# A change to a kernel

A Trainium2 kernel in Tile for eight cores. Each change is traced through the code before it is run; then its result is given, and at the end why.

## The inputs

From the reference program:

~~~python
kernel_name = 'mk_conv_preact_d1_conv_nchw256_54c41c'
~~~

The reference program's inputs, by name, type and shape, before any split over the cores:

~~~text
x: bfloat16 [64, 256, 28, 28]
L0_conv_M: bfloat16 [256, 256, 3, 3]
L0_conv_Z: bfloat16 [8, 256, 256, 3, 3]
L0_conv_alpha: bfloat16 [256, 1, 1]
L0_conv_rv: bfloat16 [1, 8]
~~~

## The kernel

This version passes the check below.

~~~python
import numpy as np
import concourse.bass as bass
from concourse import mybir
from concourse.libnrt import PhysicalAddress, logical_to_physical_core_id
from concourse.replica_groups import get_dma_mask_from_physical
CORES = ("core_a", "core_b", "hbm")
BF = mybir.dt.bfloat16
F32 = mybir.dt.float32
ALU = mybir.AluOpType
ACT = mybir.ActivationFunctionType
AX = mybir.AxisListType
GROUPS = [list(range(8))]
SLOTS = 6
NI = 8
HW = 784
T = 14
W = 28
def input_shard_spec():
    return {
        "x": (CORES, None, None, None),
        "L0_conv_M": (CORES, None, None, None),
        "L0_conv_Z": (None, CORES, None, None, None),
    }
def _tables():
    p = np.arange(128)
    neg = np.where(p[:, None] // 8 == p[None, :] // 8, -1.0, 0.0).astype(np.float32)
    pick = (p[:96, None] % 32 == np.arange(32)[None, :]).astype(np.float32)
    return neg, pick
def kernel(tc, ins, outs):
    nc = tc.nc
    x, M, Z = ins["x"], ins["L0_conv_M"], ins["L0_conv_Z"]
    alpha, rv = ins["L0_conv_alpha"], ins["L0_conv_rv"]
    out = outs[0]
    neg_np, pick_np = _tables()
    neg_d = nc.inline_tensor(neg_np, name="neg_groups")
    pick_d = nc.inline_tensor(pick_np, name="pick32")
    from contextlib import ExitStack
    with ExitStack() as st:
        const = st.enter_context(tc.sbuf_pool(name="const", bufs=1))
        upool = st.enter_context(tc.sbuf_pool(name="u", bufs=4))
        rpool = st.enter_context(tc.sbuf_pool(name="r", bufs=2))
        tmp = st.enter_context(tc.sbuf_pool(name="tmp", bufs=2))
        opool = st.enter_context(tc.sbuf_pool(name="o", bufs=3))
        psum = st.enter_context(tc.psum_pool(name="ps", bufs=2))
        zt = [upool.tile([96, 2304], BF, name="zt", tag="u") for g in range(3)]
        xt = const.tile([128, NI, 2, HW], BF, name="xt")
        neg = const.tile([128, 128], BF, name="neg")
        pick = const.tile([96, 32], F32, name="pick")
        coef = const.tile([96, 3], BF, name="coef")
        coef32 = const.tile([96, 3], F32, name="coef32")
        rsel = const.tile([96, 3, 32], BF, name="rsel")
        al_b = const.tile([128, 2], BF, name="al_b")
        al = const.tile([128, 2], F32, name="al")
        nc.gpsimd.dma_start(neg[:], neg_d[:])
        nc.scalar.dma_start(pick[:], pick_d[:])
        nc.vector.memset(coef[0:32, 0:1], 1.0)
        for b in range(3):
            for g in range(3):
                v = 3 * g + b
                if v:
                    nc.scalar.dma_start(
                        coef[32 * b:32 * b + 32, g:g + 1],
                        rv[0:1, v - 1:v].to_broadcast([32, 1]),
                    )
        with nc.allow_non_contiguous_dma(reason="two values per partition"):
            nc.scalar.dma_start(al_b[:], alpha.rearrange("(h p) a b -> p (h a b)", p=128))
        for ic in range(2):
            cols = slice(ic * 1152, ic * 1152 + 1152)
            nc.sync.dma_start(zt[0][0:32, cols], M.rearrange("o i a b -> o (i a b)")[:, cols])
            zf = Z.rearrange("k o i a b -> (k o) (i a b)")
            nc.sync.dma_start(zt[0][32:96, cols], zf[0:64, cols])
            nc.sync.dma_start(zt[1][:, cols], zf[64:160, cols])
            nc.sync.dma_start(zt[2][:, cols], zf[160:256, cols])
        for i in range(NI):
            nc.sync.dma_start(
                xt[:, i, :, :], x[i].rearrange("(h p) a b -> p h (a b)", p=128)
            )
        nc.vector.tensor_copy(coef32[:], coef[:])
        nc.vector.tensor_copy(al[:], al_b[:])
        for g in range(3):
            nc.vector.tensor_scalar(rsel[:, g, :], pick[:], coef32[:, g:g + 1], None, op0=ALU.mult)
        gsum = const.tile([128, 2, 96], BF, name="gsum")
        g1 = const.tile([128, 2, 96], BF, name="g1")
        g1h = const.tile([128, 2, 96], BF, name="g1h")
        wmine = const.tile([128, 32, 24], BF, name="wmine")
        wm = wmine[:].rearrange("p j (q c k) -> p q c k j", q=4, c=2)
        wall = const.tile([128, 256, 24], BF, name="wall")
        slots = [const.tile([128, 7, HW], BF, name=f"slot{k}") for k in range(SLOTS)]
        cc = st.enter_context(tc.collective(
            replica_groups=GROUPS, shared_outs=[wall[:]] + [s[:] for s in slots], sems=17 + 16 - SLOTS))
        wps = psum.tile([128, 2, 512], F32, name="wps", tag="A")
        for ic in range(2):
            for tap in range(9):
                for g in range(3):
                    nc.tensor.matmul(
                        wps[:, ic, tap * 32:tap * 32 + 32],
                        zt[g][:, ic * 1152 + tap:(ic + 1) * 1152:9],
                        rsel[:, g, :],
                        start=(g == 0), stop=(g == 2),
                    )
            nc.scalar.activation(wm[:, 0, ic], wps[:, ic, 0:96].rearrange("p (k j) -> p k j", j=32), ACT.Sign)
            nc.scalar.activation(g1[:, ic, :], wps[:, ic, 96:192], ACT.Sign)
            nc.scalar.activation(wm[:, 3, ic], wps[:, ic, 192:288].rearrange("p (k j) -> p k j", j=32), ACT.Sign)
        g3 = lambda t, ic: t[:, ic, :].rearrange("p (k j) -> p k j", j=32)
        nc.vector.tensor_scalar(g1h[:], g1[:], 0.5, None, op0=ALU.mult)
        for ic in range(2):
            nc.vector.tensor_tensor(g3(gsum, ic), wm[:, 0, ic], wm[:, 3, ic], op=ALU.add)
            for q, op in ((1, ALU.add), (2, ALU.subtract)):
                nc.vector.scalar_tensor_tensor(
                    wm[:, q, ic], g3(gsum, ic), 0.5, g3(g1h, ic), op0=ALU.mult, op1=op)
        inc = cc.remote_dma_broadcast_einops(
            wall[:].rearrange("p (r j) c -> p r (j c)", r=8),
            wmine[:].rearrange("p j c -> p (j c)"),
            remote_sem=cc.sems[16], repeat="R p f -> S p R f")
        cc.wait_inc(cc.sems[16], inc, acquire=[wall[:]])
        ut = []
        for i in range(NI):
            mps = psum.tile([128, 2, 112], F32, name="mps", tag="B0")
            for ic in range(2):
                for c in range(7):
                    nc.tensor.matmul(mps[:, ic, :], neg[:], xt[:, i, ic, c * 112:c * 112 + 112],
                                     start=(c == 0), stop=(c == 6))
            nsum = tmp.tile([128, 2], F32, name="nsum")
            nc.vector.tensor_reduce(nsum[:], mps[:], axis=AX.X, op=ALU.add)
            r = rpool.tile([128, 2, HW], BF, name="r")
            for ic in range(2):
                nc.scalar.activation(r[:, ic, :], xt[:, i, ic, :], ACT.Sign,
                                     bias=nsum[:, ic:ic + 1], scale=float(8 * HW))
            u = upool.tile([128, 2, 4, T, W], BF, name="u", tag="u")
            ut.append(u)
            rr = r[:].rearrange("p c (t e w) -> p c t e w", t=T, e=2)
            ev, od = rr[:, :, :, 0, :], rr[:, :, :, 1, :]
            for ic in range(2):
                nc.vector.tensor_tensor(u[:, ic, 1], od[:, ic], ev[:, ic], op=ALU.add)
                nc.vector.tensor_tensor(u[:, ic, 2], od[:, ic], ev[:, ic], op=ALU.subtract)
                nc.vector.tensor_tensor(u[:, ic, 0, 1:T], od[:, ic, 0:T - 1], od[:, ic, 1:T], op=ALU.subtract)
                nc.vector.tensor_scalar(u[:, ic, 0, 0], od[:, ic, 0], -1.0, None, op0=ALU.mult)
                nc.vector.tensor_tensor(u[:, ic, 3, 0:T - 1], ev[:, ic, 1:T], ev[:, ic, 0:T - 1], op=ALU.subtract)
                nc.vector.tensor_scalar(u[:, ic, 3, T - 1], ev[:, ic, T - 1], -1.0, None, op0=ALU.mult)
        spans = {1: (slice(0, W), slice(0, W)), 0: (slice(1, W), slice(0, W - 1)),
                 2: (slice(0, W - 1), slice(1, W))}
        for i in range(NI):
            for oh in range(2):
                ot = opool.tile([128, HW], BF, name="ot")
                pa = psum.tile([128, 2, 512], F32, name="pa", tag="A")
                pb = [psum.tile([128, T, W], F32, name=f"pb{k}", tag=f"B{k}") for k in range(2)]
                dst = {
                    1: pa[:, 0, 0:392].rearrange("p (t w) -> p t w", t=T),
                    2: pa[:, 1, 0:392].rearrange("p (t w) -> p t w", t=T),
                    0: pb[0][:], 3: pb[1][:],
                }
                for pos in (1, 2, 0, 3):
                    n = 0
                    for ic in range(2):
                        for kx in (1, 0, 2):
                            so, si = spans[kx]
                            nc.tensor.matmul(
                                dst[pos][:, :, so],
                                wall[:, 128 * oh:128 * oh + 128, pos * 6 + ic * 3 + kx],
                                ut[i][:, ic, pos, :, si],
                                start=(n == 0), stop=(n == 5),
                            )
                            n += 1
                c12 = tmp.tile([128, 2, 392], F32, name="c12")
                nc.scalar.activation(c12[:], pa[:, :, 0:392], ACT.Copy, scale=al[:, oh:oh + 1])
                sd = tmp.tile([128, 2, 392], F32, name="sd")
                nc.vector.tensor_tensor(sd[:, 0], c12[:, 0], c12[:, 1], op=ALU.add)
                nc.vector.tensor_tensor(sd[:, 1], c12[:, 0], c12[:, 1], op=ALU.subtract)
                t2 = tmp.tile([128, 2, T, W], F32, name="t2")
                xr = xt[:, i, oh, :].rearrange("p (t e w) -> p t e w", t=T, e=2)
                for k in range(2):
                    nc.vector.scalar_tensor_tensor(
                        t2[:, k], pb[k][:], al[:, oh:oh + 1], xr[:, :, k, :],
                        op0=ALU.mult, op1=ALU.add)
                nc.vector.tensor_tensor(
                    ot[:].rearrange("p (t e w) -> p e t w", t=T, e=2),
                    t2[:], sd[:].rearrange("p e (t w) -> p e t w", t=T), op=ALU.add)
                n = 2 * i + oh
                o5 = out.rearrange("(r i) (h p) a b -> i h p r (a b)", r=8, p=128)
                for arm in tc.SwitchCoreId([mybir.EngineType.Pool, mybir.EngineType.SP], n=256):
                    rank = arm.logical % 8
                    root = arm.logical - rank
                    def phys(r):
                        return logical_to_physical_core_id(root + r, arm.node_id_4, trn_type="TRN2")
                    mask = [get_dma_mask_from_physical(phys(r), phys(0)) for r in range(8)]
                    slot = slots[n % SLOTS]
                    if rank:
                        dpa = PhysicalAddress.from_phys(phys(0), node_id=arm.node_id_4)
                        if n >= SLOTS:
                            cc.wait_inc(cc.sems[17 + n - SLOTS], 1, block_collective=True)
                        cc.remote_dma(slot[:, rank - 1], ot[:], remote_sem=cc.sems[n],
                                      pid=dpa.pnc, routing_id=dpa.rid, dma_engine_mask=mask[rank])
                    else:
                        nc.sync.dma_start(o5[i, oh, :, 0], ot[:])
                        cc.wait_inc(cc.sems[n], sum(bin(m).count("1") for m in mask[1:]), acquire=[slot[:]])
                        nc.sync.dma_start(o5[i, oh, :, 1:8], slot[:])
                        if n + SLOTS < 16:
                            for r in range(1, 8):
                                dpa = PhysicalAddress.from_phys(phys(r), node_id=arm.node_id_4)
                                back = get_dma_mask_from_physical(phys(0), phys(r))
                                cc.remote_sem_update(cc.sems[17 + n], pid=dpa.pnc, routing_id=dpa.rid,
                                                     dma_engine_mask=back & -back, release=[slot[:]])
~~~

## The check

Each version is built for the chip and then run in the instruction-level simulator with its race detector on. The run must end, and the outputs must be finite and agree with the reference within bounds. A version can fail by a data race, a semaphore race, a deadlock, NaN or inf, wrong values, a read of memory that it has not written, or a refusal by the build. The simulator fills memory that was never written with NaN and refuses most reads of bytes that still belong to an earlier tile. Tile gives a tile its slot at its first write; tiles of one tag take their slots in the order in which the code first writes them, while other ready work may be reordered; a deadlock over slots is found when the kernel is built.

## Change 1, to the kernel above

~~~diff
--- before.py
+++ after.py
@@ -139,6 +139,7 @@
                 nc.vector.tensor_scalar(u[:, ic, 3, T - 1], ev[:, ic, T - 1], -1.0, None, op0=ALU.mult)
         spans = {1: (slice(0, W), slice(0, W)), 0: (slice(1, W), slice(0, W - 1)),
                  2: (slice(0, W - 1), slice(1, W))}
+        credits = []
         for i in range(NI):
             for oh in range(2):
                 ot = opool.tile([128, HW], BF, name="ot")
@@ -177,6 +178,8 @@
                     t2[:], sd[:].rearrange("p e (t w) -> p e t w", t=T), op=ALU.add)
                 n = 2 * i + oh
                 o5 = out.rearrange("(r i) (h p) a b -> i h p r (a b)", r=8, p=128)
+                if n >= SLOTS:
+                    cc.wait_inc(cc.sems[17 + n - SLOTS], credits[n - SLOTS], block_collective=True)
                 for arm in tc.SwitchCoreId([mybir.EngineType.Pool, mybir.EngineType.SP], n=256):
                     rank = arm.logical % 8
                     root = arm.logical - rank
@@ -186,17 +189,12 @@
                     slot = slots[n % SLOTS]
                     if rank:
                         dpa = PhysicalAddress.from_phys(phys(0), node_id=arm.node_id_4)
-                        if n >= SLOTS:
-                            cc.wait_inc(cc.sems[17 + n - SLOTS], 1, block_collective=True)
                         cc.remote_dma(slot[:, rank - 1], ot[:], remote_sem=cc.sems[n],
                                       pid=dpa.pnc, routing_id=dpa.rid, dma_engine_mask=mask[rank])
                     else:
                         nc.sync.dma_start(o5[i, oh, :, 0], ot[:])
                         cc.wait_inc(cc.sems[n], sum(bin(m).count("1") for m in mask[1:]), acquire=[slot[:]])
                         nc.sync.dma_start(o5[i, oh, :, 1:8], slot[:])
-                        if n + SLOTS < 16:
-                            for r in range(1, 8):
-                                dpa = PhysicalAddress.from_phys(phys(r), node_id=arm.node_id_4)
-                                back = get_dma_mask_from_physical(phys(0), phys(r))
-                                cc.remote_sem_update(cc.sems[17 + n], pid=dpa.pnc, routing_id=dpa.rid,
-                                                     dma_engine_mask=back & -back, release=[slot[:]])
+                if n + SLOTS < 16:
+                    credit = cc.remote_sem_update_broadcast(cc.sems[17 + n], release=[slots[n % SLOTS][:]])
+                    credits.append(credit.ins.remote_sem_inc())
~~~

### Trace

1. The hunks in order.
- Hunk 1 adds a Python list `credits = []` before the output loop.
- Hunk 2 adds, before the `SwitchCoreId` block, a wait on `cc.sems[17 + n - SLOTS]` for `credits[n - SLOTS]`, on every core, when `n >= SLOTS`.
- Hunk 3 removes the wait for 1 in the `if rank:` arm and the loop of seven `remote_sem_update` calls in rank 0's arm. After the switch, every core now issues `cc.remote_sem_update_broadcast(cc.sems[17 + n], release=[slots[n % SLOTS][:]])` when `n + SLOTS < 16`, and appends its increment to `credits`.
- No tile, PSUM bank, tag or shape changes.

2. Index ranges. `SLOTS` is 6, so `sems=17 + 16 - SLOTS` is 27, with indices 0 to 26. Credits go out for n = 0 to 9, on semaphores 17 to 26. Waits run for n = 6 to 15, on `17 + n - 6`, also 17 to 26.
- At n = 0 there is no wait, and the append makes `credits[0]`.
- At n = 5 the append makes `credits[5]`, and there is still no wait.
- At n = 6 the wait reads `credits[0]` on semaphore 17; the list holds six entries.
- At n = 9 the wait reads `credits[3]` and the last credit, on semaphore 26, is sent.
- At n = 15 the wait reads `credits[9]` on semaphore 26.

Every list read follows its append, and no index leaves the range. Semaphores 0 to 15 remain the data arrivals and 16 the weight gather, so no semaphore gains a second use.

3. Could a wait be met by the wrong increments? Each credit semaphore is raised for one n only, and waited on once per core. Formerly rank 0 alone raised it by 1 at each other rank, with the one-bit mask `back & -back`. Now the broadcast over `GROUPS` raises it from every core, and the wait uses `credit.ins.remote_sem_inc()` in place of the constant 1. If that value is the total a receiver gets per round, which is the counterpart of `inc` from `remote_dma_broadcast_einops` in the weight gather, the wait ends only after all senders have contributed. A partial set cannot meet a full total. The definition of `remote_sem_inc` is not printed, so its value is taken from its name and place of use. Rank 0 also receives increments now, and the common wait consumes them there too.

4. Does a full credit still prove that rank 0's slot is free? Slot 0 at n = 0: seven ranks write `slot[:, rank - 1]`. Rank 0 waits on `cc.sems[0]` with `acquire=[slot[:]]`, then issues `nc.sync.dma_start(o5[i, oh, :, 1:8], slot[:])`. The old update sat in that arm with `release=[slot[:]]`. The new one sits behind the switch with the release on the same tile, `slots[0]`. Is a read inside an arm visible to a release outside it? The switch arms already read `ot`, which later trips overwrite outside the arms, so accesses inside arms need tracking across the switch boundary. The release therefore has to cover the store's completion, not merely its issue. The Trainium skill's DMA page says that only the full completion increment shows the transfer done, and the release names the operand whose reader has to finish. Since the total includes rank 0's contribution, a sender at n = 6 cannot write slot 0 before that store has ended.

5. What do the other ranks release? On rank 3, `slots[0]` is named as the destination of `cc.remote_dma`, which lands in rank 0's memory. No instruction reads rank 3's own copy. Its credit is thus redundant for safety, and at most delayed until its send is retired. Nothing uninitialised is read.

6. Can the additional senders close a circle of waits? Rank 0 at n = 6 waits for credit 0 from all ranks. Rank r sends credit 0 after its send for n = 0, which waits for nothing remote beyond the weight gather. Rank 0 sends credit 0 after the seven arrivals for n = 0. At n = 7 all wait for credit 1, sent in trip 1. At n = 15 all wait for credit 9, sent in trip 9, whose own gate is credit 3. Every dependency goes six trips backward, so the cross-core order has no cycle.

7. Could the scheduler raise the n = 6 wait above this core's own credit 0? The wait formerly lived inside the switch, which is scheduled as one unit. Outside, it has no `acquire` operand to tie it to slot 0. If it were free to start early on the queue that issues collectives, each core could wait before sending and the run would hang. The line carries `block_collective=True`, which names an ordering against collective operations. The earlier sends and credits are such operations, and so is the `remote_dma` in the following switch. With that ordering the wait stays after trip 5's sends and ahead of trip 6's. How the flag is built is not printed; this is the residual risk.

8. Does moving the wait lose the gate on the data? In the passing code it stood just above `cc.remote_dma` in the same arm. Now it is just above the switch with the same flag, and only `logical_to_physical_core_id` and mask computations stand between. Rank 0 gains a wait before its own local store of `ot`; this costs time, and `ot` with `bufs=3` is merely held longer. The wait depends on earlier trips only.

9. Remaining resources. The broadcast uses no SBUF tile and no PSUM. The arithmetic path, `pa`, `pb`, `c12`, `t2` and `ot`, is untouched, so finite values and bounds do not move. The Trainium skill's hang page warns of remote writes beside crossbar transposes; no DMA here transposes.

10. Weighing. No certain fault emerges. The riskiest new access is a sender's `cc.remote_dma` into rank 0's reused slot at n = 6; the line that closes it is the wait on `credits[n - SLOTS]`, fed by the broadcast with `release=[slots[n % SLOTS][:]]`. The chief doubt is a hang if the unanchored wait can move, and after that a mismatched increment total. A pass is the forecast.

Verdict before the run: it passes the check (chance of passing: 68 in 100).

### Result

The version passed the check.

## Why change 1 passed

A near version deadlocked:

~~~text
concourse.bass_interp.DeadlockException: Deadlock detected!
 Core 2 deadlocked waiting for Sem128 (DMAHOSTGEN0_88), sem=64 is_ge 112 in instruction I-40063
 Core 2 deadlocked waiting for Sem118 (collective_17_88), sem=16 is_ge 128 in instruction I-23371
~~~

From that version to this one:

~~~diff
--- before.py
+++ after.py
@@ -198,3 +198,3 @@
                 if n + SLOTS < 16:
                     credit = cc.remote_sem_update_broadcast(cc.sems[17 + n], release=[slots[n % SLOTS][:]])
-                    credits.append(credit.ins.remote_sem_inc() * 8)
+                    credits.append(credit.ins.remote_sem_inc())
~~~

The place most easily broken is the size of the credit wait, `credits[n - SLOTS]`. The rule comes from the tools' settled facts: in this kernel `remote_sem_update_broadcast` has each sender add 2 to every receiver's semaphore, 16 in all from eight cores. The message agrees. The near version appended `credit.ins.remote_sem_inc() * 8`, and core 2 hung at `sem=16 is_ge 128` on `collective_17_88`, likely `cc.sems[17]`, the first credit. All eight contributions had arrived, and 128 / 8 = 16 is what `remote_sem_inc()` returns, so it is already the receiver's total. The other wait, `sem=64 is_ge 112`, is likely a consequence.

In the passing version `credits.append(credit.ins.remote_sem_inc())` asks for 16: reachable, and not met without rank 0's share of 2. That share carries `release=[slots[n % SLOTS][:]]`, so it follows the store `nc.sync.dma_start(o5[i, oh, :, 1:8], slot[:])`, which itself follows the arrivals through `acquire=[slot[:]]`. The wait with `block_collective=True` holds this collective's later sends, so the `cc.remote_dma` of trip 6 cannot overwrite slot 0 early. Earlier sends and credits stand before it and are not held, so the order has no cycle. The pass covers the simulator; a chip run is not run.

The trace in hindsight. Step 3 decided it, taking `remote_sem_inc()` as the receiver's total; that value was a guess from its name, and the near run confirms 16.

Step 6 is false in "Every dependency goes six trips backward": rank 0's credit for n waits for arrivals of the same trip n. There is still no cycle, since those sends need only credit n - 6.

Step 8 is false in "Rank 0 gains a wait before its own local store of `ot`": the Pool wait holds this collective's later sends, signals and waits, and the store is issued on `nc.sync`.

Step 5's "delayed until its send is retired" is a guess that the result does not settle. Step 7's doubt about a wait moving up is settled by the pass, and by the near run, in which all eight credits had reached core 2 (`sem=16`) while its wait was still pending.

To carry over. When a credit changes from one sender's signal to a broadcast, check whether the builder's increment is per sender or the receiver's total, and that the wait equals what all senders add, including the core whose read frees the buffer.
